# Start-up of the two dense phases: load order, a separate semaphore and a deferred split for the projection weight, plus two interleaving constants of the attention phase

A Trainium2 kernel in raw Bass, reviewed for correctness before it was run.

## The reference

~~~python
import numpy as np
import jax
import jax.numpy as jnp
def _softmax(x, axis=-1):
    return jax.nn.softmax(x, axis=axis)
def _gelu(x):
    return jax.nn.gelu(x, approximate=True)
def _silu(x):
    return jax.nn.silu(x)
def _sigmoid(x):
    return jax.nn.sigmoid(x)
def _layernorm(x, axis=-1, eps=1e-05):
    m = jnp.mean(x, axis=axis, keepdims=True)
    v = jnp.var(x, axis=axis, keepdims=True)
    return (x - m) / jnp.sqrt(v + eps)
def _scatter_add(tgt, idx, src, axis=0):
    return tgt.at[idx].add(src)
def _segment_sum(src, seg, n):
    return jax.ops.segment_sum(src, seg, n)
kernel_name = 'mk_macaron_d1_jaxref_r2_fcdcc5'
def setup_inputs(seed: int=0):
    np.random.seed(seed)
    _w = jnp.asarray
    def _L0_attn_setup():
        import jax, jax.numpy as jnp
        import numpy as np
        import math
        B, T, D, H = (2, 1024, 512, 16)
        DH = D // H
        def _rope_tensor(t, dh):
            pos = jnp.arange(t, dtype=jnp.float32)
            angles = pos[:, None] / 10000.0 ** (jnp.arange(0, dh, 2, dtype=jnp.float32) / dh)
            rope = jnp.stack([jnp.cos(angles), jnp.sin(angles)], axis=-1).reshape(t, dh)
            return rope
        def _rotate(x):
            return jnp.stack([-x[..., 1::2], x[..., 0::2]], axis=-1).reshape(x.shape)
        key = jax.random.key(seed)
        k1, k2, k3 = jax.random.split(key, 3)
        x = jax.random.normal(k1, (B, T, D), dtype=jnp.float32)
        Wqkv = jax.random.normal(k2, (3 * D, D), dtype=jnp.float32) * 0.02
        bqkv = jnp.zeros((3 * D,), dtype=jnp.float32)
        Wproj = jax.random.normal(k3, (D, D), dtype=jnp.float32) * 0.02
        bproj = jnp.zeros((D,), dtype=jnp.float32)
        return {'x': x, 'Wqkv': Wqkv, 'bqkv': bqkv, 'Wproj': Wproj, 'bproj': bproj}
    _L0_attn_in = _L0_attn_setup()
    def _L0_ffn_setup():
        import jax, jax.numpy as jnp
        import numpy as np
        D_MODEL = 512
        M = 64
        INNER = 16
        key = jax.random.key(seed)
        ks = jax.random.split(key, 9)
        def init(k, shape, fan_in):
            bound = 1.0 / np.sqrt(fan_in)
            return jax.random.uniform(k, shape, jnp.float32, -bound, bound)
        x = jax.random.normal(ks[0], (16, 2048, D_MODEL), dtype=jnp.float32)
        Win = init(ks[1], (D_MODEL, M), D_MODEL)
        bin_ = init(ks[2], (M,), D_MODEL)
        W1 = init(ks[3], (M, INNER), 1)
        b1 = init(ks[4], (M, INNER), 1)
        W2 = init(ks[5], (M, INNER), INNER)
        b2 = init(ks[6], (M,), INNER)
        Wout = init(ks[7], (M, D_MODEL), M)
        bout = init(ks[8], (D_MODEL,), M)
        return {'x': x, 'Win': Win, 'bin_': bin_, 'W1': W1, 'b1': b1, 'W2': W2, 'b2': b2, 'Wout': Wout, 'bout': bout}
    _L0_ffn_in = _L0_ffn_setup()
    _d = {'L0_attn_x': _L0_attn_in['x'], 'L0_attn_Wqkv': _L0_attn_in['Wqkv'], 'L0_attn_bqkv': _L0_attn_in['bqkv'], 'L0_attn_Wproj': _L0_attn_in['Wproj'], 'L0_attn_bproj': _L0_attn_in['bproj'], 'L0_ffn_Win': _L0_ffn_in['Win'], 'L0_ffn_bin_': _L0_ffn_in['bin_'], 'L0_ffn_W1': _L0_ffn_in['W1'], 'L0_ffn_b1': _L0_ffn_in['b1'], 'L0_ffn_W2': _L0_ffn_in['W2'], 'L0_ffn_b2': _L0_ffn_in['b2'], 'L0_ffn_Wout': _L0_ffn_in['Wout'], 'L0_ffn_bout': _L0_ffn_in['bout']}
    _x0 = _d['L0_attn_x']
    _d['L0_attn_x'] = jax.random.normal(jax.random.fold_in(jax.random.key(seed), 1), (4, 2048, 512), dtype=_x0.dtype)
    del _x0
    return _d
def reference(L0_attn_x, L0_attn_Wqkv, L0_attn_bqkv, L0_attn_Wproj, L0_attn_bproj, L0_ffn_Win, L0_ffn_bin_, L0_ffn_W1, L0_ffn_b1, L0_ffn_W2, L0_ffn_b2, L0_ffn_Wout, L0_ffn_bout):
    def _L0_attn_ref(x, Wqkv, bqkv, Wproj, bproj):
        import jax, jax.numpy as jnp
        import numpy as np
        import math
        B, T, D, H = (2, 1024, 512, 16)
        DH = D // H
        def _rope_tensor(t, dh):
            pos = jnp.arange(t, dtype=jnp.float32)
            angles = pos[:, None] / 10000.0 ** (jnp.arange(0, dh, 2, dtype=jnp.float32) / dh)
            rope = jnp.stack([jnp.cos(angles), jnp.sin(angles)], axis=-1).reshape(t, dh)
            return rope
        def _rotate(x):
            return jnp.stack([-x[..., 1::2], x[..., 0::2]], axis=-1).reshape(x.shape)
        b, t, d = x.shape
        qkv = x @ Wqkv.T + bqkv
        qkv = qkv.reshape(b, t, H, 3 * DH).transpose(0, 2, 1, 3)
        q, k, v = jnp.split(qkv, 3, axis=-1)
        rope = _rope_tensor(t, DH)
        q = q * rope + _rotate(q) * (1.0 - rope)
        k = k * rope + _rotate(k) * (1.0 - rope)
        att = jnp.einsum('bhtd,bhsd->bhts', q, k) * (1.0 / math.sqrt(DH))
        causal = jnp.tril(jnp.ones((t, t), dtype=bool))
        att = jnp.where(causal, att, -jnp.inf)
        att = jax.nn.softmax(att, axis=-1)
        y = jnp.einsum('bhts,bhsd->bhtd', att, v)
        y = y.transpose(0, 2, 1, 3).reshape(b, t, d)
        return y @ Wproj.T + bproj
    def _L0_ffn_ref(x, Win, bin_, W1, b1, W2, b2, Wout, bout):
        import jax, jax.numpy as jnp
        import numpy as np
        D_MODEL = 512
        M = 64
        INNER = 16
        s = jnp.einsum('btd,dm->btm', x, Win) + bin_
        h = jax.nn.relu(s[..., None] * W1 + b1)
        g = jnp.einsum('btmh,mh->btm', h, W2) + b2
        out = jnp.einsum('btm,md->btd', g, Wout) + bout
        return out
    x = L0_attn_x
    x = x + 0.5 * _L0_ffn_ref(_layernorm(x, axis=-1), L0_ffn_Win, L0_ffn_bin_, L0_ffn_W1, L0_ffn_b1, L0_ffn_W2, L0_ffn_b2, L0_ffn_Wout, L0_ffn_bout)
    x = x + _L0_attn_ref(_layernorm(x, axis=-1), L0_attn_Wqkv, L0_attn_bqkv, L0_attn_Wproj, L0_attn_bproj)
    x = x + 0.5 * _L0_ffn_ref(_layernorm(x, axis=-1), L0_ffn_Win, L0_ffn_bin_, L0_ffn_W1, L0_ffn_b1, L0_ffn_W2, L0_ffn_b2, L0_ffn_Wout, L0_ffn_bout)
    return x
_drawn_inputs = setup_inputs
def setup_inputs(seed=0):
    import zlib
    import numpy as np
    out = dict(_drawn_inputs(seed))
    spreads = {'L0_attn_bqkv': (0.0, 0.1), 'L0_attn_bproj': (0.0, 0.1)}
    factors = {'L0_ffn_bin_': 8.0}
    for name, (base, spread) in spreads.items():
        noise = np.random.default_rng([zlib.crc32(name.encode()), seed]).standard_normal(out[name].shape)
        drawn = base * np.exp(spread * noise) if base else spread * noise
        out[name] = jnp.asarray(drawn.astype(out[name].dtype))
    for name, factor in factors.items():
        out[name] = (out[name] * factor).astype(out[name].dtype)
    return out
~~~

## The kernel before

This version passed the check below.

Parts that the change does not touch are left out, as marked.

~~~python
from contextlib import ExitStack
import numpy as np
import concourse.bass as bass
from concourse import mybir
F32 = mybir.dt.float32
F32R = mybir.dt.float32r
BF16 = mybir.dt.bfloat16
ALU = mybir.AluOpType
ACT = mybir.ActivationFunctionType
AX_X = mybir.AxisListType.X
P = 128
B, S, D, H = 4, 2048, 512, 16
DH = D // H
TOK = B * S
M, INNER = 64, 16
KC = D // P
GT = 4
GTOK = GT * P
NG = TOK // GTOK
GB = S // GTOK
HG = 4
NHG = H // HG
NE = M * INNER // P
EPS = 1e-5
MASK = -3.0e38
SPLITS = ((0, 0), (0, 1), (1, 0))
T_BANKS = F_BANKS = Q_BANKS = R_BANKS = 2
STAT_TICKS = 3 * GT
NORM_TICKS = STAT_TICKS + 5
HALVES = 2 * GT
LATE = HALVES - 2
TURNED_SLOTS, PARTS_SLOTS = 2, 4
# ... lines 33 to 50 left out
def dense(nc, first, w, x_in_all, x_out_all, yt_all, qk_t, v_all):
# ... lines 52 to 65 left out
    with ExitStack() as ctx:
        def sb(n, shape, dt=F32):
            return ctx.enter_context(nc.sbuf_tensor(name + n, shape, dt))
        def psum(n):
            return ctx.enter_context(nc.psum_tensor(name + n, [P, 2, GTOK], F32))
        def sem(n):
            return ctx.enter_context(nc.semaphore(name + n))
# ... lines 73 to 78 left out
        w2 = sb("w2", [P, NE, DH])
        b2 = sb("b2", [P, 1])
        w_out = sb("w_out", [P, D])
        x_sb = sb("x_sb", [P, 2, GT, D])
        xn = sb("xn", [P, GT, D])
# ... lines 84 to 87 left out
        rstd = sb("rstd", [P, 4, GT])
        n_xt = 2 if first else 1
        xt = sb("xt", [P, n_xt, 2, KC, GTOK], F32R)
        s_parts = sb("s_parts", [P, GTOK], F32R)
        hid = sb("hid", [P, NE, GTOK])
        inner = sb("inner", [P, GTOK])
        cols = 3 * D if first else D
        w_mm = sb("w_mm", [P, 2, KC, cols], F32R)
        bias = sb("bias", [P, cols])
        if first:
            qkv = sb("qkv", [P, GT, 3 * D])
            stage = qkv
            turned_in = sb("turned_in", [P, TURNED_SLOTS, 2 * D])
            products = sb("products", [P, 2, 2 * D])
            staged = products
            rope = sb("rope", [P, 2, GT, 2, 2, DH])
            qk_parts = sb("qk_parts", [P, PARTS_SLOTS, 2, GTOK], F32R)
        else:
            stage = sb("stage", [P, KC, D])
            staged = sb("staged", [P, 2, 2 * D])
            y_sb = sb("y_sb", [P, 2, KC, GTOK])
            x_raw = sb("x_raw", [P, 2, GT, D])
            y_parts = sb("y_parts", [P, 2, KC, GTOK], F32R)
        sel32 = staged[:, 0, :].rearrange("p (e q) -> p e q", e=NE)
        win32 = staged[:, 1, 0:KC * P].rearrange("p (k m) -> p k m", k=KC)
        ps_t, ps_f = psum("ps_t"), psum("ps_f")
        if first:
            ps_q, ps_r = psum("ps_q"), psum("ps_r")
        weights_in = sem("weights_in")
        weights_set = sem("weights_set")
        x_in = [sem("x_in0"), sem("x_in1")]
        x_out = [sem("x_out0"), sem("x_out1")]
        ticks = sem("ticks")
        std_done = sem("std_done")
        xn_done = sem("xn_done")
        t_done = sem("t_done")
        t_first = sem("t_first")
        t_free = sem("t_free")
        f_done = sem("f_done")
        s_first = sem("s_first")
        f_free = {"dve": sem("f_free_dve"), "act": sem("f_free_act")}
        if first:
            rope_in = [sem("rope_in0"), sem("rope_in1")]
            v_out = sem("v_out")
            q_done = sem("q_done")
            q_free = sem("q_free")
            rope_mul = sem("rope_mul")
            rope_done = sem("rope_done")
            r_done = sem("r_done")
            r_first = sem("r_first")
            r_free = sem("r_free")
            qk_out = [sem("qk_out%d" % n) for n in range(PARTS_SLOTS)]
        else:
            y_in = [sem("y_in0"), sem("y_in1")]
            y_first = sem("y_first")
            y_split = sem("y_split")
            x_biased = sem("x_biased")
        n_f = len(f_uses)
        f_per = {e: f_owner.count(e) for e in f_free}
        f_nth = [f_owner[:i + 1].count(f_owner[i]) for i in range(n_f)]
        SLOT_CREDIT, F_DONE_CREDIT, Q_DONE_CREDIT, T_DONE_CREDIT = 2, 16, 1, 8
        V_OUT_CREDIT, QK_OUT_CREDIT, N_LOADS = 16, 32, 12
        X_OUT_CREDIT, R_DONE_CREDIT = 0 if first else 16, 2 * TURNED_SLOTS
        parts_uses = HALVES // PARTS_SLOTS
        def wait_f_bank(eng, g, n):
            m = n - F_BANKS
            owner = f_owner[m]
            nth = f_nth[m] - (f_per[owner] if m < 0 else 0)
            eng.wait_ge(f_free[owner], g * f_per[owner] + (SLOT_CREDIT + nth))
        def wait_f_taken(eng, g, use):
            n = f_uses.index(use)
            eng.wait_ge(f_free[f_owner[n]], g * f_per[f_owner[n]] + (SLOT_CREDIT + f_nth[n]))
        low, high = -max(offset.values()), NG - min(offset.values())
        mid_low, mid_high = -min(offset.values()), NG - 2 - (offset["reload"] if first else offset["split"])
        pairs = (mid_high - mid_low) // 2
        def schedule(eng, step):
            for c in range(low, mid_low):
                step(0, c)
            with eng.Fori(0, pairs) as i:
                step(i, mid_low)
                step(i, mid_low + 1)
            for c in range(mid_low + 2 * pairs, high):
                step(0, c)
        def at(kind, i, c):
            c += offset[kind]
            if isinstance(i, int) and not 0 <= c < NG:
                return None
            return i * 2 + c, i + c // 2, c % 2
        with nc.Block() as block:
            @block.sync
            def _(sp):
                loads = [(ident[:, :], w["ident"]), (sel32[:, :, :], w["sel"]),
                         (win32[:, :, 0:M], w["w_in"].rearrange("(k p) m -> p k m", p=P)),
                         (win32[:, :, M:P], w["w_in"].rearrange("(k p) m -> p k m", p=P)),
                         (b_in[:, :], w["b_in"]), (w1[:, :], w["w1"]), (b1[:, :], w["b1"]),
                         (w2[:, :, :], w["w2"]), (b2[:, :], w["b2"]), (w_out[:, :], w["w_out"]),
                         (bias[:, :], (w["b_qkv"] if first else w["b_proj"]).partition_broadcast(P)),
                         (stage[:, :, :], (w["w_qkv"] if first else w["w_proj"]).rearrange("(k p) n -> p k n", p=P))]
                for dst, src in loads:
                    sp.dma_start(dst, src).then_inc(weights_in, 16)
                assert len(loads) == N_LOADS
                def tokens(g):
                    return bass.ds(g * GTOK, GTOK)
                def load_x(g, slot):
                    dst = x_sb if first else x_raw
                    sp.dma_start(dst[:, slot, :, :], x_in_all[tokens(g), :].rearrange("(j p) d -> p j d", p=P))\
                      .then_inc(x_in[slot], 16)
                def load_y(g, slot):
                    sp.dma_start(y_sb[:, slot, :, :], yt_all[bass.ds(g, 1), :, :, :].rearrange(
                        "o h p s -> p (o h) s")).then_inc(y_in[slot], 16)
                def load_rope(g, slot):
                    sp.dma_start(rope[:, slot, :, :, :, :].rearrange("p j a b d -> p j (a b d)"),
                                 w["rope"][tokens(g), :].rearrange("(j p) c -> p j c", p=P)).then_inc(rope_in[slot], 16)
                for g in range(2):
                    if not first:
                        load_y(g, g)
                    load_x(g, g)
                    if first:
                        load_rope(g, g)
                def store_qk(i, c, kind, some):
                    g, _, _ = at(kind, i, c)
                    for h in some:
                        tile, half = h // 2, h % 2
                        at_tokens = bass.ds(i * (2 * GTOK) + (GTOK * (c + offset[kind]) + P * tile), P)
                        sp.wait_ge(r_free, g * HALVES + (R_BANKS + h + 1))
                        for part in range(2):
                            sp.dma_start(qk_t[NHG * half:NHG * half + NHG, part, :, at_tokens].rearrange("h p s -> p h s"),
                                         qk_parts[:, h % PARTS_SLOTS, part, :].bitcast(F32).rearrange(
                                             "p (h s) -> p h s", h=NHG)).then_inc(qk_out[h % PARTS_SLOTS], 16)
                def store_v(i, c):
                    g, _, slot = at("turn_late", i, c)
                    sp.wait_ge(q_free, g * (3 * GT) + (Q_BANKS + 3 * GT))
                    sp.dma_start(v_all[tokens(g), :].rearrange("(j p) d -> p j d", p=P),
                                 qkv[:, :, 2 * D:3 * D]).then_inc(v_out, 16)
                    if not isinstance(i, int) or g + 2 < NG:
                        sp.wait_ge(rope_mul, g * (4 * GT) + 4 * GT)
                        load_rope(g + 2, slot)
                def reload_x(i, c):
                    g, half, slot = at("reload", i, c)
                    if not isinstance(i, int) or g + 2 < NG:
                        sp.wait_ge(x_out[slot], half * 16 + 16)
                        sp.wait_ge(xn_done, g * (norms * GT) + norms * GT)
                        load_x(g + 2, slot)
                def store_x(i, c):
                    g, _, slot = at("ffn", i, c)
# ... lines 233 to 235 left out
                def reload_x_raw(i, c):
                    g, _, slot = at("proj", i, c)
                    if not isinstance(i, int) or g + 2 < NG:
                        sp.wait_ge(x_biased, g * GT + GT)
                        load_x(g + 2, slot)
                def reload_y(i, c):
                    g, _, slot = at("split", i, c)
                    if not isinstance(i, int) or g + 2 < NG:
                        sp.wait_ge(y_split, g + 1)
                        load_y(g + 2, slot)
# ... lines 246 to 268 left out
                if first:
                    for slot in range(PARTS_SLOTS):
                        sp.wait_ge(qk_out[slot], QK_OUT_CREDIT + NG * parts_uses * 32)
                    sp.wait_ge(v_out, V_OUT_CREDIT + 16 * NG)
            @block.gpsimd
            def _(pool):
                def rotate(i, c, j):
# ... lines 276 to 280 left out
                    for n in range(2):
                        src = qkv[:, j, n * D:n * D + D].rearrange("p (h t i) -> p h t i", h=H, t=2)
                        for m in range(2):
                            table = rope[:, slot, j, n, m, :].rearrange("p (t i) -> p t i", t=2).unsqueeze(1)
                            pool.tensor_tensor(products[:, m, n * D:n * D + D].rearrange("p (h t i) -> p h t i", h=H, t=2),
                                               src if m == 0 else src[:, :, ::-1, :],
                                               table.broadcast_to([P, H, 2, DH // 2]), ALU.mult).then_inc(rope_mul, 1)
                def add_bias(i, c):
# ... lines 289 to 291 left out
                    for j in range(GT):
                        pool.tensor_tensor(x_sb[:, slot, j, :], x_raw[:, slot, j, :], bias[:, :], ALU.add)\
                            .then_inc(x_biased, 1)
                def split(i, c):
                    g, _, slot = at("split", i, c)
                    pool.wait_ge(y_first, g + 1)
                    pool.tensor_tensor(y_parts[:, 1, :, :], y_sb[:, slot, :, :], y_parts[:, 0, :, :].bitcast(F32),
                                       ALU.subtract).then_inc(y_split, 1)
                def step(i, c):
                    for kind, *x in order:
                        if not at(kind, i, c):
                            continue
                        if kind == "rope":
                            rotate(i, c, *x)
                        elif kind == "split":
                            split(i, c)
                        elif kind == "proj" and x[0] == 0:
                            add_bias(i, c)
                if not first:
                    pool.sem_inc(x_out[0], X_OUT_CREDIT)
                    pool.sem_inc(x_out[1], X_OUT_CREDIT)
                    pool.wait_ge(weights_in, 16 * N_LOADS)
                schedule(pool, step)
            @block.tensor
            def _(pe):
                pe.sem_inc(f_done, F_DONE_CREDIT)
                pe.sem_inc(t_done, T_DONE_CREDIT)
                if first:
                    pe.sem_inc(q_done, Q_DONE_CREDIT)
                    pe.sem_inc(r_done, R_DONE_CREDIT)
                pe.wait_ge(weights_in, 16 * N_LOADS)
                pe.wait_ge(weights_set, 5)
                def turn(i, c, n, kc):
                    g, _, _ = at("turn", i, c)
                    use = t_uses.index(("turn", n, kc))
                    if kc == 0:
                        pe.wait_ge(xn_done, g * (norms * GT) + GT * (n + 1))
                    pe.wait_ge(t_free, g * len(t_uses) + (use + 1))
                    for j in range(GT):
                        mm = pe.transpose(ps_t[:, use % 2, P * j:P * j + P], xn[:, j, P * kc:P * kc + P], ident[:, :])
                    mm.then_inc(t_done, 1)
                def proj(i, c, j):
                    g, _, _ = at("proj", i, c)
                    use = t_uses.index(("proj", j))
                    if j == 0:
                        pe.wait_ge(y_split, g + 1)
                    pe.wait_ge(t_free, g * len(t_uses) + (use + 1))
                    for kc in range(KC):
                        for y_part, w_part in SPLITS:
                            mm = pe.matmul(ps_t[:, use % 2, :], y_parts[:, y_part, kc, P * j:P * j + P],
                                           w_mm[:, w_part, kc, :], start=kc == 0 and (y_part, w_part) == SPLITS[0],
                                           stop=kc == KC - 1 and (y_part, w_part) == SPLITS[-1])
                    mm.then_inc(t_done, 1)
                def inputs(i, c):
                    g, _, _ = at("s", i, c)
                    use = f_uses.index(("s",))
                    pe.wait_ge(t_free, g * len(t_uses) + (T_BANKS + t_uses.index(("turn", 0, KC - 1)) + 1))
                    wait_f_bank(pe, g, use)
                    for kc in range(KC):
                        for w_part, x_part in SPLITS:
                            mm = pe.matmul(ps_f[:, use % 2, :], win[:, w_part, kc, :], xt[:, 0, x_part, kc, :],
                                           start=kc == 0 and (w_part, x_part) == SPLITS[0],
                                           stop=kc == KC - 1 and (w_part, x_part) == SPLITS[-1])
# ... lines 355 to 363 left out
                def inner_out(i, c):
# ... lines 365 to 368 left out
                    for j in range(NE):
                        lane = slice(DH * (j % 4), DH * (j % 4) + DH)
                        mm = pe.matmul(ps_f[lane, use % 2, :], w2[:, j, :], hid[:, j, :], start=j < 4, stop=j >= NE - 4)
                    mm.then_inc(f_done, 1)
                def ffn(i, c, j):
# ... lines 374 to 377 left out
                    wait_f_bank(pe, g, use)
                    pe.matmul(ps_f[:, use % 2, :], inner[:, P * j:P * j + P], w_out[:, :], start=True, stop=True)\
                      .then_inc(f_done, 1)
                def project(i, c, j, n):
                    g, _, _ = at("qkv", i, c)
                    use = q_uses.index(("qkv", j, n))
                    if use == 0:
                        pe.wait_ge(t_free, g * len(t_uses) + (T_BANKS + len(t_uses)))
                    pe.wait_ge(q_free, g * len(q_uses) + (use + 1))
                    for kc in range(KC):
                        for x_part, w_part in SPLITS:
                            mm = pe.matmul(ps_q[:, use % 2, :], xt[:, 1, x_part, kc, P * j:P * j + P],
                                           w_mm[:, w_part, kc, D * n:D * n + D],
                                           start=kc == 0 and (x_part, w_part) == SPLITS[0],
                                           stop=kc == KC - 1 and (x_part, w_part) == SPLITS[-1])
                    mm.then_inc(q_done, 1)
                def turn_heads(i, c, h):
                    g, _, _ = at("turn_qk" if h < LATE else "turn_late", i, c)
                    tile, half = h // 2, h % 2
                    if half == 0:
                        pe.wait_ge(rope_done, g * GT + (1 + tile + 1))
                    pe.wait_ge(r_free, g * HALVES + (h + 1))
                    for hg in range(NHG):
                        mm = pe.transpose(ps_r[:, h % 2, P * hg:P * hg + P],
                                          turned_in[:, tile % TURNED_SLOTS, D * half + P * hg:D * half + P * hg + P],
                                          ident[:, :])
                    mm.then_inc(r_done, 1)
                do = {"turn": turn, "proj": proj, "s": inputs, "hidden": hidden, "inner": inner_out, "ffn": ffn,
                      "qkv": project, "turn_qk": turn_heads, "turn_late": turn_heads}
                def step(i, c):
                    for kind, *x in order:
                        if kind in do and at(kind, i, c):
                            do[kind](i, c, *x)
                schedule(pe, step)
            @block.scalar
            def _(act):
                act.sem_inc(f_free["act"], SLOT_CREDIT)
                if first:
                    for slot in range(PARTS_SLOTS):
                        act.sem_inc(qk_out[slot], QK_OUT_CREDIT)
                act.wait_ge(weights_in, 16 * N_LOADS)
                def norm(i, c, n):
                    g, _, _ = at("norm", i, c)
                    act.wait_ge(ticks, g * (norms * NORM_TICKS) + (NORM_TICKS * n + STAT_TICKS))
                    act.activation(std[:, :], var_eps[:, :], ACT.Sqrt).then_inc(std_done, 1)
                def turn(i, c, n, kc):
                    g, _, _ = at("turn", i, c)
                    use = t_uses.index(("turn", n, kc))
                    act.wait_ge(t_done, g * len(t_uses) + (T_DONE_CREDIT + use + 1))
                    if kc == 0:
                        if n == 0:
                            act.wait_ge(f_done, g * n_f + (F_DONE_CREDIT - n_f + f_uses.index(("s",)) + 1))
                        else:
                            act.wait_ge(q_done, g * len(q_uses) + Q_DONE_CREDIT)
                    act.copy(xt[:, n, 0, kc, :], ps_t[:, use % 2, :]).then_inc(t_first, 1)
                def split(i, c):
                    g, half, slot = at("split", i, c)
                    act.wait_ge(y_in[slot], half * 16 + 16)
                    act.wait_ge(t_done, g * len(t_uses) + (T_DONE_CREDIT + GT - len(t_uses)))
                    act.copy(y_parts[:, 0, :, :], y_sb[:, slot, :, :]).then_inc(y_first, 1)
                def inputs(i, c):
                    g, _, _ = at("s", i, c)
                    use = f_uses.index(("s",))
                    act.wait_ge(f_done, g * n_f + (F_DONE_CREDIT + use + 1))
                    act.activation(s_parts[:, :], ps_f[:, use % 2, :], ACT.Identity, bias=b_in[:, 0:1])\
                       .then_inc(s_first, 1)
                def hidden(i, c, j):
                    g, _, _ = at("hidden", i, c)
                    use = f_uses.index(("hidden", j))
                    act.wait_ge(f_done, g * n_f + (F_DONE_CREDIT + use + 1))
                    act.activation(hid[:, j, :], ps_f[:, use % 2, :], ACT.Relu, bias=b1[:, j:j + 1],
                                   scale=w1[:, j:j + 1]).then_inc(f_free["act"], 1)
                def inner_out(i, c):
                    g, _, _ = at("inner", i, c)
                    use = f_uses.index(("inner",))
                    act.wait_ge(f_done, g * n_f + (F_DONE_CREDIT + use + 1))
                    act.activation(inner[:, :], ps_f[:, use % 2, :], ACT.Identity, bias=b2[:, 0:1])\
                       .then_inc(f_free["act"], 1)
                def turn_heads(i, c, h):
                    g, _, _ = at("turn_qk" if h < LATE else "turn_late", i, c)
                    act.wait_ge(r_done, g * HALVES + (R_DONE_CREDIT + h + 1))
                    slot = h % PARTS_SLOTS
                    act.wait_ge(qk_out[slot], g * (32 * parts_uses) + (32 * (h // PARTS_SLOTS) + QK_OUT_CREDIT))
                    act.copy(qk_parts[:, slot, 0, :], ps_r[:, h % 2, :]).then_inc(r_first, 1)
                do = {"norm": norm, "turn": turn, "split": split, "s": inputs, "hidden": hidden, "inner": inner_out,
                      "turn_qk": turn_heads, "turn_late": turn_heads}
                def step(i, c):
                    for kind, *x in order:
                        if kind in do and at(kind, i, c):
                            do[kind](i, c, *x)
                schedule(act, step)
            @block.vector
            def _(dve):
                dve.sem_inc(t_free, T_BANKS)
                dve.sem_inc(f_free["dve"], SLOT_CREDIT)
                if first:
                    dve.sem_inc(q_free, Q_BANKS)
                    dve.sem_inc(r_free, R_BANKS)
                    dve.sem_inc(rope_done, 1)
                    dve.sem_inc(v_out, V_OUT_CREDIT)
                dve.wait_ge(weights_in, 16 * N_LOADS)
                dve.tensor_copy(sel[:, :, :], sel32[:, :, :]).then_inc(weights_set, 1)
                dve.tensor_copy(win[:, 0, :, :], win32[:, :, :]).then_inc(weights_set, 1)
                dve.tensor_copy(w_mm[:, 0, :, :], stage[:, :, :]).then_inc(weights_set, 1)
                dve.wait_ge(weights_set, 3)
                dve.tensor_tensor(win[:, 1, :, :], win32[:, :, :], win[:, 0, :, :].bitcast(F32), ALU.subtract)\
                   .then_inc(weights_set, 1)
                dve.tensor_tensor(w_mm[:, 1, :, :], stage[:, :, :], w_mm[:, 0, :, :].bitcast(F32), ALU.subtract)\
                   .then_inc(weights_set, 1)
                dve.wait_ge(weights_set, 5)
                def statistics(i, c, n):
                    g, half, slot = at("stats", i, c)
                    base = NORM_TICKS * n
                    def tick(m):
                        dve.wait_ge(ticks, g * (norms * NORM_TICKS) + (base + m))
                    if not first:
                        dve.wait_ge(t_free, g * len(t_uses) + (T_BANKS + GT))
                    elif n == 0:
                        dve.wait_ge(x_in[slot], half * 16 + 16)
                    else:
                        wait_f_taken(dve, g, ("ffn", GT - 1))
                    def aggregate(j):
                        dve.bn_aggr(mean_var[:, j, :], stats[:, j, :]).then_inc(ticks, 1)
                    def add_eps(j):
                        dve.tensor_scalar(var_eps[:, j:j + 1], mean_var[:, j, 1:2], EPS, None, ALU.add)\
                           .then_inc(ticks, 1)
                    for j in range(GT):
                        if j >= 2:
# ... lines 506 to 519 left out
                def norm(i, c, n):
# ... lines 521 to 535 left out
                    for j in range(GT):
                        dve.tensor_scalar(xn[:, j, :], x_sb[:, slot, j, :], mean_var[:, j, 0:1], rstd[:, 3, j:j + 1],
                                          ALU.subtract, ALU.mult).then_inc(xn_done, 1)
                def turn(i, c, n, kc):
                    g, _, _ = at("turn", i, c)
                    use = t_uses.index(("turn", n, kc))
                    dve.wait_ge(t_first, g * (norms * KC) + (KC * n + kc + 1))
                    dve.tensor_tensor(xt[:, n, 1, kc, :], ps_t[:, use % 2, :], xt[:, n, 0, kc, :].bitcast(F32),
                                      ALU.subtract).then_inc(t_free, 1)
                def proj(i, c, j):
                    g, _, slot = at("proj", i, c)
                    use = t_uses.index(("proj", j))
                    dve.wait_ge(t_done, g * len(t_uses) + (T_DONE_CREDIT + use + 1))
                    dve.wait_ge(x_biased, g * GT + (j + 1))
                    dve.tensor_tensor(x_sb[:, slot, j, :], ps_t[:, use % 2, :], x_sb[:, slot, j, :], ALU.add)\
                       .then_inc(t_free, 1)
                def inputs(i, c):
                    g, _, _ = at("s", i, c)
                    use = f_uses.index(("s",))
                    dve.wait_ge(s_first, g + 1)
                    dve.scalar_tensor_tensor(out=s_parts[M:P, :], in0=ps_f[M:P, use % 2, :], scalar=b_in[M:P, 0:1],
                                             in1=s_parts[M:P, :].bitcast(F32), op0=ALU.add, op1=ALU.subtract)\
                       .then_inc(f_free["dve"], 1)
                def ffn(i, c, j):
# ... lines 560 to 565 left out
                def project(i, c, j, n):
                    g, _, _ = at("qkv", i, c)
                    use = q_uses.index(("qkv", j, n))
                    if use == 2:
                        dve.wait_ge(v_out, g * 16 + V_OUT_CREDIT)
                    dve.wait_ge(q_done, g * len(q_uses) + (Q_DONE_CREDIT + use + 1))
                    dve.tensor_tensor(qkv[:, j, D * n:D * n + D], ps_q[:, use % 2, :], bias[:, D * n:D * n + D], ALU.add)\
                       .then_inc(q_free, 1)
                def rotate(i, c, j):
                    g, _, _ = at("rope", i, c)
                    dve.wait_ge(rope_mul, g * (4 * GT) + 4 * (j + 1))
                    dve.wait_ge(r_done, g * HALVES + (R_DONE_CREDIT + 2 * (j - TURNED_SLOTS + 1)))
                    dve.tensor_tensor(turned_in[:, j % TURNED_SLOTS, :], products[:, 0, :], products[:, 1, :], ALU.add)\
                       .then_inc(rope_done, 1)
                def turn_heads(i, c, h):
                    g, _, _ = at("turn_qk" if h < LATE else "turn_late", i, c)
                    parts = qk_parts[:, h % PARTS_SLOTS, :, :]
                    dve.wait_ge(r_first, g * HALVES + (h + 1))
                    dve.tensor_tensor(parts[:, 1, :], ps_r[:, h % 2, :], parts[:, 0, :].bitcast(F32), ALU.subtract)\
                       .then_inc(r_free, 1)
                do = {"stats": statistics, "norm": norm, "turn": turn, "proj": proj, "s": inputs,
                      "ffn": ffn, "qkv": project, "rope": rotate, "turn_qk": turn_heads,
                      "turn_late": turn_heads}
                def step(i, c):
                    for kind, *x in order:
                        if kind in do and at(kind, i, c):
                            do[kind](i, c, *x)
                schedule(dve, step)
N_IT = B * NHG
M_BANKS = 3
ST_BANKS = 3
PT_SLOTS = 4
QUAD = 4
SUM_SLOTS = 2
PACE = 1.05
FIRST_TOPS = 4
SUM_LAG = 3
Q_ROWS = 3 * DH + 2
def main_steps():
    return [(g, j) for g in reversed(range(GB)) for j in range(GT * (g + 1))]
def off_diagonal(k):
    g, j = main_steps()[k]
    return j < GT * g
def quads():
    return [k for k, (g, j) in enumerate(main_steps()) if j < GT * g and j % QUAD == 0]
def adds_through(k):
    return sum((QUAD - 1) if k >= first + QUAD - 1 else max(1, k - first) for first in quads() if k >= first)
def max_steps():
    out, due = [], []
    for h in range(HG):
        for g in range(GB):
            for r in range(GT):
                for c in range(g + 1):
                    out.append(("chunk", h, g, r, c))
                    if due and len(out) >= due[0][0]:
                        out.append(due.pop(0)[1])
            due.append((len(out) + 6, ("rows", h, g)))
    return out + [d[1] for d in due]
def merged_steps(with_max=True):
    main, tops = main_steps(), max_steps() if with_max else []
    small = []
    for k in range(len(main) + 1):
        if k < len(main):
            small += [("st", k, h) for h in range(HG)]
        if k > 0:
            small += [("pv", k - 1)]
            small += [("sum", first) for first in quads() if first + QUAD - 1 + SUM_LAG == k - 1]
            if not off_diagonal(k - 1):
                small += [("den", k - 1)]
    def tensor_time(step):
# ... lines 636 to 661 left out
def attention(nc, qk_t, v_all, yt_all, ident_in, masks_in):
# ... lines 663 to 677 left out
    with ExitStack() as ctx:
        def sb(name, shape, dt=F32):
            return ctx.enter_context(nc.sbuf_tensor(name, shape, dt))
        def psum(name, shape):
            return ctx.enter_context(nc.psum_tensor(name, shape, F32))
        def sem(name):
            return ctx.enter_context(nc.semaphore(name))
# ... lines 685 to 721 left out
        Y_CREDIT, Y_OUT_CREDIT = 1, 1
        with nc.Block() as block:
            @block.sync
            def _(sp):
                sp.dma_start(ident[:, :], ident_in).then_inc(consts_in, 16)
                sp.dma_start(masks32[:, :, :], masks_in).then_inc(consts_in, 16)
                def load_qk(b, hg, a):
                    for tile, half, parts in ((q_sb, 0, (0, 0, 1)), (k_sb, NHG, (0, 1, 0))):
                        for n, part in enumerate(parts):
                            src = qk_t[hg + half, part, :, bass.ds(b * S, S)]
                            sp.dma_start(tile[DH * n:DH * n + DH, a, :, :].bitcast(F32),
                                         src.rearrange("(h d) s -> d h s", h=HG)).then_inc(qk_in[a], 16)
                def load_v(b, hg, a):
                    src = v_all[bass.ds(b * S, S), hg * P:hg * P + P]
                    sp.dma_start(v_sb[:, a, :, :], src.rearrange("(j p) c -> p j c", p=P)).then_inc(v_in[a], 16)
                def store(b, hg, n):
                    sp.wait_ge(y_done, b * (NHG * GB) + (hg * GB + n + 1))
                    dst = yt_all[bass.ds(b * GB + groups[n], 1), hg, :, :]
                    sp.dma_start(dst.rearrange("o p s -> (o p) s"), y_den[:, n % 2, 0, :]).then_inc(y_out[n % 2], 16)
                def batch(b, last):
                    for hg in range(NHG):
# ... lines 743 to 761 left out
            def _(pool):
# ... lines 763 to 768 left out
                def add_quad(it, u):
                    out = sums[:, u % SUM_SLOTS, :, :]
                    pool.wait_ge(sums_used, it * len(firsts) + (u + 1))
                    for n in range(1, QUAD):
                        k = firsts[u] + n
# ... lines 774 to 791 left out
            def _(pe):
# ... lines 793 to 797 left out
                def wait_bank(it, n):
                    m = last_use(n, M_BANKS, n_tops)
                    taken, per = (max_free, n_chunks) if tops[m][0] == "chunk" else (rows_taken, n_rows)
                    pe.wait_ge(taken, it * per + (per + M_BANKS + nth_of_kind[m] - (per if m < 0 else 0)))
                def chunk(it, loads, a, step):
                    _, h, g, r, c = step
                    n = top_at[step]
                    if n == 0:
                        pe.wait_ge(qk_in[a], loads * (6 * 16))
                    wait_bank(it, n)
                    diagonal = c == g
# ... lines 809 to 824 left out
                def scores_t(it, a, k, h):
# ... lines 826 to 837 left out
                    mm.then_inc(st_done, 1)
                def products(it, loads, a, k):
                    g, j = main[k]
                    if k == 0:
                        pe.wait_ge(v_in[a], loads * 16)
                    if j == 0:
                        pe.wait_ge(y_taken, it * GB + (Y_CREDIT + groups.index(g)))
# ... lines 845 to 852 left out
                def denominators(it, step):
# ... lines 854 to 865 left out
                    mm.then_inc(sums_used if kind == "sum" else pv_done, 1)
                def iteration(it, loads, a, ahead):
                    for step in both if ahead is not None else main_only:
                        if step[0] == "st":
# ... lines 870 to 936 left out
            def _(dve):
                dve.sem_inc(max_free, M_BANKS)
                dve.wait_ge(consts_in, 32)
                dve.tensor_copy(ident_bf[:, :], ident[:, :]).then_inc(consts_set, 1)
                dve.tensor_copy(masks_bf[:, :, :], masks32[:, :, :]).then_inc(consts_set, 1)
                def take_max(im, step):
# ... lines 943 to 957 left out
                def second_part(im, u, h, g):
                    dve.wait_ge(tops_done, im * (2 * n_rows) + (2 * u + 2))
                    dve.tensor_tensor(neg_parts[:, u % 2, :, 1].bitcast(F32R), neg_max[:, u % 2, :],
                                      neg_parts[:, u % 2, :, 0], ALU.subtract).then_inc(rows_ready, 1)
                def reciprocal(it, n, r):
                    if r == 0:
# ... lines 964 to 995 left out
def macaron_block(nc, x, w, out):
    x_mid = nc.dram_tensor("x_mid", (TOK, D), F32).ap()
    qk_t = nc.dram_tensor("qk_t", (2 * NHG, 2, P, TOK), F32).ap()
    v_all = nc.dram_tensor("v_all", (TOK, D), F32).ap()
    yt_all = nc.dram_tensor("yt_all", (NG, NHG, P, GTOK), F32).ap()
# ... lines 1001 to 1003 left out
def constants():
# ... lines 1005 to 1016 left out
    c["rope"] = np.tile(table.reshape(S, 4 * DH), (B, 1))
    return c
def kernel(L0_attn_x, L0_attn_Wqkv, L0_attn_bqkv, L0_attn_Wproj, L0_attn_bproj, L0_ffn_Win, L0_ffn_bin_, L0_ffn_W1,
# ... lines 1020 to 1049 left out
    aps = {k: nc.dram_tensor("in_" + k, v.shape, F32, kind="ExternalInput").ap() for k, v in arrays.items()}
    out = nc.dram_tensor("out", (TOK, D), F32, kind="ExternalOutput").ap()
# ... lines 1052 to 1055 left out
~~~

## The change

The change shortens the start of both dense phases. The first activations are loaded ahead of the weights, and the large projection weight gets its own semaphore, `w_mm_in`. The first pipeline step then needs only the small FFN weights. The vector engine splits the projection weight into its two float32r parts at the start of the second step, and the tensor engine waits for that split there. In attention, `PACE` and `FIRST_TOPS` are retuned to change how the row-max work for the next iteration is spread among the main steps.

~~~diff
--- before.py
+++ after.py
@@ -113,8 +113,9 @@
         ps_t, ps_f = psum("ps_t"), psum("ps_f")
         if first:
             ps_q, ps_r = psum("ps_q"), psum("ps_r")
         weights_in = sem("weights_in")
+        w_mm_in = sem("w_mm_in")
         weights_set = sem("weights_set")
         x_in = [sem("x_in0"), sem("x_in1")]
         x_out = [sem("x_out0"), sem("x_out1")]
         ticks = sem("ticks")
@@ -145,9 +146,9 @@
         n_f = len(f_uses)
         f_per = {e: f_owner.count(e) for e in f_free}
         f_nth = [f_owner[:i + 1].count(f_owner[i]) for i in range(n_f)]
         SLOT_CREDIT, F_DONE_CREDIT, Q_DONE_CREDIT, T_DONE_CREDIT = 2, 16, 1, 8
-        V_OUT_CREDIT, QK_OUT_CREDIT, N_LOADS = 16, 32, 12
+        V_OUT_CREDIT, QK_OUT_CREDIT, N_LOADS = 16, 32, 11
         X_OUT_CREDIT, R_DONE_CREDIT = 0 if first else 16, 2 * TURNED_SLOTS
         parts_uses = HALVES // PARTS_SLOTS
         def wait_f_bank(eng, g, n):
             m = n - F_BANKS
@@ -175,18 +176,8 @@
             return i * 2 + c, i + c // 2, c % 2
         with nc.Block() as block:
             @block.sync
             def _(sp):
-                loads = [(ident[:, :], w["ident"]), (sel32[:, :, :], w["sel"]),
-                         (win32[:, :, 0:M], w["w_in"].rearrange("(k p) m -> p k m", p=P)),
-                         (win32[:, :, M:P], w["w_in"].rearrange("(k p) m -> p k m", p=P)),
-                         (b_in[:, :], w["b_in"]), (w1[:, :], w["w1"]), (b1[:, :], w["b1"]),
-                         (w2[:, :, :], w["w2"]), (b2[:, :], w["b2"]), (w_out[:, :], w["w_out"]),
-                         (bias[:, :], (w["b_qkv"] if first else w["b_proj"]).partition_broadcast(P)),
-                         (stage[:, :, :], (w["w_qkv"] if first else w["w_proj"]).rearrange("(k p) n -> p k n", p=P))]
-                for dst, src in loads:
-                    sp.dma_start(dst, src).then_inc(weights_in, 16)
-                assert len(loads) == N_LOADS
                 def tokens(g):
                     return bass.ds(g * GTOK, GTOK)
                 def load_x(g, slot):
                     dst = x_sb if first else x_raw
@@ -197,14 +188,31 @@
                         "o h p s -> p (o h) s")).then_inc(y_in[slot], 16)
                 def load_rope(g, slot):
                     sp.dma_start(rope[:, slot, :, :, :, :].rearrange("p j a b d -> p j (a b d)"),
                                  w["rope"][tokens(g), :].rearrange("(j p) c -> p j c", p=P)).then_inc(rope_in[slot], 16)
-                for g in range(2):
-                    if not first:
-                        load_y(g, g)
-                    load_x(g, g)
-                    if first:
-                        load_rope(g, g)
+                if first:
+                    load_x(0, 0)
+                else:
+                    load_y(0, 0)
+                loads = [(ident[:, :], w["ident"]), (sel32[:, :, :], w["sel"]),
+                         (win32[:, :, 0:M], w["w_in"].rearrange("(k p) m -> p k m", p=P)),
+                         (win32[:, :, M:P], w["w_in"].rearrange("(k p) m -> p k m", p=P)),
+                         (b_in[:, :], w["b_in"]), (w1[:, :], w["w1"]), (b1[:, :], w["b1"]),
+                         (w2[:, :, :], w["w2"]), (b2[:, :], w["b2"]), (w_out[:, :], w["w_out"]),
+                         (bias[:, :], (w["b_qkv"] if first else w["b_proj"]).partition_broadcast(P))]
+                for dst, src in loads:
+                    sp.dma_start(dst, src).then_inc(weights_in, 16)
+                assert len(loads) == N_LOADS
+                sp.dma_start(stage[:, :, :], (w["w_qkv"] if first else w["w_proj"]).rearrange("(k p) n -> p k n", p=P))\
+                  .then_inc(w_mm_in, 16)
+                if first:
+                    load_rope(0, 0)
+                    load_x(1, 1)
+                    load_rope(1, 1)
+                else:
+                    load_x(0, 0)
+                    load_y(1, 1)
+                    load_x(1, 1)
                 def store_qk(i, c, kind, some):
                     g, _, _ = at(kind, i, c)
                     for h in some:
                         tile, half = h // 2, h % 2
@@ -319,9 +327,9 @@
                 if first:
                     pe.sem_inc(q_done, Q_DONE_CREDIT)
                     pe.sem_inc(r_done, R_DONE_CREDIT)
                 pe.wait_ge(weights_in, 16 * N_LOADS)
-                pe.wait_ge(weights_set, 5)
+                pe.wait_ge(weights_set, 3)
                 def turn(i, c, n, kc):
                     g, _, _ = at("turn", i, c)
                     use = t_uses.index(("turn", n, kc))
                     if kc == 0:
@@ -404,8 +412,10 @@
                     mm.then_inc(r_done, 1)
                 do = {"turn": turn, "proj": proj, "s": inputs, "hidden": hidden, "inner": inner_out, "ffn": ffn,
                       "qkv": project, "turn_qk": turn_heads, "turn_late": turn_heads}
                 def step(i, c):
+                    if c == low + 1:
+                        pe.wait_ge(weights_set, 5)
                     for kind, *x in order:
                         if kind in do and at(kind, i, c):
                             do[kind](i, c, *x)
                 schedule(pe, step)
@@ -475,17 +485,20 @@
                     dve.sem_inc(r_free, R_BANKS)
                     dve.sem_inc(rope_done, 1)
                     dve.sem_inc(v_out, V_OUT_CREDIT)
                 dve.wait_ge(weights_in, 16 * N_LOADS)
+                dve.tensor_copy(win[:, 0, :, :], win32[:, :, :]).then_inc(weights_set, 1)
                 dve.tensor_copy(sel[:, :, :], sel32[:, :, :]).then_inc(weights_set, 1)
-                dve.tensor_copy(win[:, 0, :, :], win32[:, :, :]).then_inc(weights_set, 1)
-                dve.tensor_copy(w_mm[:, 0, :, :], stage[:, :, :]).then_inc(weights_set, 1)
-                dve.wait_ge(weights_set, 3)
+                dve.wait_ge(weights_set, 1)
                 dve.tensor_tensor(win[:, 1, :, :], win32[:, :, :], win[:, 0, :, :].bitcast(F32), ALU.subtract)\
                    .then_inc(weights_set, 1)
-                dve.tensor_tensor(w_mm[:, 1, :, :], stage[:, :, :], w_mm[:, 0, :, :].bitcast(F32), ALU.subtract)\
-                   .then_inc(weights_set, 1)
-                dve.wait_ge(weights_set, 5)
+                def split_w_mm():
+                    dve.wait_ge(w_mm_in, 16)
+                    dve.tensor_copy(w_mm[:, 0, :, :], stage[:, :, :]).then_inc(weights_set, 1)
+                    dve.wait_ge(weights_set, 4)
+                    dve.tensor_tensor(w_mm[:, 1, :, :], stage[:, :, :], w_mm[:, 0, :, :].bitcast(F32), ALU.subtract)\
+                       .then_inc(weights_set, 1)
+                    dve.wait_ge(weights_set, 5)
                 def statistics(i, c, n):
                     g, half, slot = at("stats", i, c)
                     base = NORM_TICKS * n
                     def tick(m):
@@ -586,8 +599,10 @@
                 do = {"stats": statistics, "norm": norm, "turn": turn, "proj": proj, "s": inputs,
                       "ffn": ffn, "qkv": project, "rope": rotate, "turn_qk": turn_heads,
                       "turn_late": turn_heads}
                 def step(i, c):
+                    if c == low + 1:
+                        split_w_mm()
                     for kind, *x in order:
                         if kind in do and at(kind, i, c):
                             do[kind](i, c, *x)
                 schedule(dve, step)
@@ -596,10 +611,10 @@
 ST_BANKS = 3
 PT_SLOTS = 4
 QUAD = 4
 SUM_SLOTS = 2
-PACE = 1.05
-FIRST_TOPS = 4
+PACE = 1.0
+FIRST_TOPS = 6
 SUM_LAG = 3
 Q_ROWS = 3 * DH + 2
 def main_steps():
     return [(g, j) for g in reversed(range(GB)) for j in range(GT * (g + 1))]
~~~

## The check

The check is the build for the chip, then a run in the instruction-level simulator with its race detector on. The run must end, and the outputs must be finite and agree with the reference within bounds. The ways it can end:

A. it passes
B. a data race: two accesses to the same memory (SBUF, PSUM or DRAM) that nothing orders, a PSUM bank conflict among them
C. a semaphore race: a wait that different increments can meet, or an increment or clear that is not ordered with a wait and can change what the wait sees
D. deadlock or hang: instructions wait on each other for ever, whether the build finds the cycle, the simulator stops, or the run times out
E. NaN or inf turns up in an output or on the way
F. wrong values: finite, but they differ from the reference by more than the check allows
G. a read of memory that was never written or still holds another tile's data, or an access out of bounds
H. the build refuses the kernel: no space, an operand or instruction that the hardware rules do not allow, or a check of the builder such as low-precision accumulation
I. the chip stops the program with an error

## The review, before the run

**Placement of the deferred split (highest risk).** `split_w_mm()` and `pe.wait_ge(weights_set, 5)` run under `if c == low + 1`. Two conditions must hold.

- No user of `w_mm` may run at `c == low`.
- `low + 1` must lie in the unrolled prologue. If it equalled `mid_low`, the split would sit inside `Fori`. In the first dense phase it would then re-split `qkv` data as weights, and in both it would write `w_mm` while PE reads it.

The prologue is `range(low, mid_low)`, so it needs max offset minus min offset of at least 2. The offset table is not shown, so this is inferred.

- First phase: `stats` 0 and `stats` 1 share one offset, and statistics 1 waits for `("ffn", GT - 1)` of the same group. Stats through ffn therefore occupy one step. Placing `qkv` one step later and `turn_late` one more gives a span of 2, with `qkv(0)` exactly at `low + 1`. The split name `turn_late` and the `LATE` cut fit this.
- Second phase: `split` leads, `proj` plausibly follows one step later and the FFN after that. Again `proj(0)` falls at `low + 1`.

**`weights_set` counts.** Only DVE increments it, in order.

- 1 is the `win` high part, 2 is `sel`, 3 is the `win` low part, 4 is the `w_mm` high part and 5 is the `w_mm` low part.
- DVE `wait_ge(weights_set, 1)` precedes the subtraction that reads `win[:, 0]`. The `win` copy is now issued first, so in-order completion makes 1 mean the right thing.
- PE waits for 3 before any use of `win` or `sel`, and for 5 before `w_mm`. `split_w_mm` waits for 4 before its subtraction. All are correct.

**`weights_in`.** There are 11 loads, `N_LOADS` is 11 and the assert agrees. PE, ACT, DVE and (in the second phase) Pool wait for 176, the full total. `bias` is still among the 11. `w_mm_in` receives 16 once and is waited for at 16.

**Aliases in the first phase.**

- `stage` is `qkv`. The weight DMA is ordered before DVE reads by `w_mm_in`. DVE's wait for 5 finishes both reads before `project` writes `qkv`.
- `sel32` and `win32` live in `products`, which Pool writes in `rotate`. Those products need projected `qkv`, which DVE produces only after waiting for 5. The `sel` copy and `win` subtraction are therefore complete, although the early wait for 5 is gone.
- During step `low`, DVE touches statistics, `xn`, `xt`, `s_parts` and `x_sb`, none of which overlaps the staging tensors.

**Deadlock at the new boundary.** DVE reaches `split_w_mm` after its step `low`. That step needs PE work only from step `low`, and PE does that work with `weights_set` at 3. The split itself waits on a DMA issued unconditionally and on DVE's own increments. PE's wait for 5 comes at the start of its next step. There is no cycle.

**Reordered first loads.** First phase: x0, weights, w_qkv, rope0, x1, rope1. Second: y0, weights, w_proj, x0, y1, x1. Each `x_in`, `y_in` and `rope_in` semaphore still gets one increment of 16, so the waits on `half * 16 + 16` are unchanged. `load_y(0, 0)` now opens the second phase, but it was already issued there with no wait of its own; phase ordering is unchanged.

**Attention constants.** `wait_bank` handles reuse of the `M_BANKS = 3` banks. By `max_steps`, the first `rows` entry is due at 10. `PACE` changes the merge order only. The merge body is hidden, so a dropped tail or inconsistent engine order cannot be wholly excluded.

**Numerics, space, shapes.** The arithmetic, dtypes and tensor sizes are the same. One semaphore is added per dense phase.

The place that deserves the least trust is `c == low + 1`, because it rests on an offset table with a span of at least two.

Chances: A 0.79, B 0.05, C 0.03, D 0.05, E 0.01, F 0.02, G 0.03, H 0.01, I 0.01.

Forecast: A.

## The result

The version passed the check.

## Which parts matter

Each of these was run through the same check:

- the change without its part at lines 201 to 206 (from `for g in range(2):`) of the kernel before: deadlocked ("DeadlockException: Deadlock detected! / simulate(): machine quiescent with 17 timeline(s) still parked — deadlock: /   core 0 I-2715: parked on SemWait { wait: SyncWait { sync_type: semaphore, id: 100, ant_name: Some("f_weights_in"), wait_mode: sem_ge_imm, wait_value: Some(176), wait_reg: None }, receive_overhead_ns: 4 }")
- the change without its part at lines 323 to 408 (from `pe.wait_ge(weights_set, 5)`) of the kernel before: deadlocked ("DeadlockException: Deadlock detected! / simulate(): machine quiescent with 17 timeline(s) still parked — deadlock: /   core 0 I-2729: parked on SemWait { wait: SyncWait { sync_type: semaphore, id: 110, ant_name: Some("f_t_done"), wait_mode: sem_ge_imm, wait_value: Some(9), wait_reg: None }, receive_overhead_ns: 4 }")

## Why

**The deferred split against the users of `w_mm`.** `split_w_mm()` and PE's `pe.wait_ge(weights_set, 5)` both sit under `if c == low + 1`. This is sound if nothing reads `w_mm` at `c == low`, and if `low + 1` belongs to the unrolled `range(low, mid_low)`.

By the definitions of `low` and `mid_low`, the prologue has max offset minus min offset trips, so that span must be at least 2. The offset table is left out. The pass under the race detector fits both conditions but does not print them. A span of 1 would put the split inside `Fori`. In the first phase a later trip would then split `qkv` data as weights (not run).

**PE's entry wait.** The run without the PE part leaves the entry wait at 5, and it deadlocks. In code order, for the first phase:

- PE waits for 5 before `schedule`, hence before any `turn`.
- ACT's `turn` waits for `t_done` before it raises `t_first`.
- DVE's `turn`, which by the review's inference about the offsets falls in step `low`, waits for `t_first` before DVE can finish that step.
- DVE calls `split_w_mm()`, which makes increments 4 and 5, only at the head of step `low + 1`.

So DVE waits for ACT, ACT for PE, and PE for DVE. The printed wait for 9 on `f_t_done` fits ACT's `T_DONE_CREDIT + use + 1` with `g` and `use` both 0, that is 8 + 0 + 1. PE's credit had already supplied the 8. The tool line does not name the engine. With the entry wait at 3, DVE supplies all three increments before its own schedule and the cycle is gone.

**The two halves of the load move.** One hunk deletes the `loads` list and its loop, and another puts them back after the first activation load. The run without the second half issues no weight load at all. It parks on `f_weights_in` for 176, which is 16 × 11. This shows that the hunks belong together. It says nothing about whether the new load order matters.

**`weights_in` and `w_mm_in`.** All printed waits on `weights_in` ask for the full 11 × 16, and `assert len(loads) == N_LOADS` ties the list to the constant. The large load has its own semaphore with one increment of 16 and one wait for 16. The Trainium skill's "DMA: Bandwidth & Descriptors" says that a partial count does not tell which bytes have landed. Waiting for 176 on one semaphore shared by 12 loads would therefore have been unsafe (not run).

**The order of `weights_set`.** DVE makes the increments in the order `win` high, `sel`, `win` low, `w_mm` high, `w_mm` low. The `win` copy was moved ahead of the `sel` copy, so `dve.wait_ge(weights_set, 1)` covers the operand of the next subtraction. With the old order, 1 would mean only that `sel` was copied (not run).

**Aliases.** In the first phase `stage` is `qkv`, and `sel32` and `win32` lie in `products`. The final `dve.wait_ge(weights_set, 5)` in `split_w_mm` completes every DVE read of them before DVE's first `project` writes `qkv`. Pool's products are formed from `qkv`. The lines of `rotate` that wait for it are left out.

**Not settled.** `PACE` and `FIRST_TOPS` were never run apart from the rest, and the merge body is left out. Nothing shown measures whether start-up became faster.

## On a chip

The simulator pass does not show the time saved at start-up, nor how the reordered loads overlap on real DMA engines; nothing shown measures either. The printed waits on the load semaphores ask for full counts, as the skill's DMA page requires, so the data they guard should not depend on which load lands first. The waits on `rope_in`, and on `x_in` in the second phase, are in lines left out.

## The review in hindsight

The review forecast A and was right. The deciding step was the boundary argument: "That step needs PE work only from step `low`, and PE does that work with `weights_set` at 3." The run with PE's entry wait left at 5 confirms it from the other side, because DVE's step `low` depends on PE and the split comes only after it.

It singled out `c == low + 1` and derived the condition of a span of at least 2 from `low` and `mid_low`. It marked the offset table as inferred rather than known. Its count of the five `weights_set` increments and of 176 against 11 loads agrees with the code and with the value in the tool message. Its figure for the first `rows` entry, due at 10, follows from `max_steps`: 4 chunks plus 6.

No real flaw shows. It did not spell out that leaving the entry wait at 5 would deadlock, but its statement that PE does the work of step `low` with `weights_set` at 3 implies that case.

## What to carry to other kernels

When set-up work moves from before a pipeline into one of its steps, lower every entry wait that counted it, and put a wait for the full count ahead of the first use of the set-up on each engine that uses it. An engine that still waits for the old total before its first step can block the very step that leads to the set-up. When one load is taken out of a group that shares a DMA semaphore, give it its own semaphore, order every reader of its data behind a wait on that semaphore, and lower the group's total, since a partial count does not tell which bytes have landed. Move the issue of the loads as one piece: with the removal applied and the re-insertion missing, the run deadlocked with a wait for the weights parked.
